# A change to a kernel

A Trainium2 kernel in Tile for eight cores. Each change is traced through the code before it is run; then its result is given, and at the end why.

## The inputs

From the reference program:

~~~python
kernel_name = 'mk_adaln_d1_jaxref_r8_30023c'
~~~

The reference program's inputs, by name, type and shape, before any split over the cores:

~~~text
L0_attn_inputs: bfloat16 [2, 1024, 512]
L0_attn_conv_w: bfloat16 [3, 512, 384]
L0_attn_conv_b: bfloat16 [384]
L0_attn_wq: bfloat16 [128, 16, 64]
L0_attn_bq: bfloat16 [16, 64]
L0_attn_wk: bfloat16 [128, 16, 64]
L0_attn_bk: bfloat16 [16, 64]
L0_attn_wv: bfloat16 [128, 16, 64]
L0_attn_bv: bfloat16 [16, 64]
L0_attn_wo: bfloat16 [16, 64, 128]
L0_attn_bo: bfloat16 [128]
L0_attn_proj_w: bfloat16 [128, 512]
L0_attn_proj_b: bfloat16 [512]
L0_ffn_base_w: bfloat16 [512, 512]
L0_ffn_base_b: bfloat16 [512]
L0_ffn_A: bfloat16 [64, 512]
L0_ffn_B: bfloat16 [16, 512, 64]
L0_ffn_router_w: bfloat16 [16, 512]
L0_c: bfloat16 [2, 512]
L0_wmod: bfloat16 [512, 3072]
~~~

## The kernel

This version passes the check below.

~~~python
import numpy as np
import concourse.bass as bass
from concourse import mybir
BF = mybir.dt.bfloat16
F32 = mybir.dt.float32
OP = mybir.AluOpType
AF = mybir.ActivationFunctionType
AX = mybir.AxisListType
NEG = -1e30
EPS = 1e-5
ALL = ("core_a", "core_b", "hbm")
def input_shard_spec():
    return {
        "L0_wmod": (None, ALL),
        "L0_ffn_B": (ALL, None, None),
        "L0_ffn_base_w": (ALL, None),
    }
def kernel(tc, ins, outs):
    nc = tc.nc
    ins = {k: v[:] for k, v in ins.items()}
    out = outs[0][:].flatten_outer_dims()
    x_d = ins["L0_attn_inputs"].flatten_outer_dims()
    with (
        tc.sbuf_pool(name="w", bufs=1) as wp,
        tc.sbuf_pool(name="a", bufs=2) as ap_,
        tc.psum_pool(name="ps", bufs=1) as pp,
        tc.tile_pool(name="dr", bufs=1, space=bass.MemoryType.DRAM) as dp,
    ):
        def W(name, shape, dt=BF):
            return wp.tile(shape, dt, name=name)
        def PS(tag, shape, dt=F32):
            return pp.tile(shape, dt, name=tag, tag=tag)
        def T(name, shape, dt=BF):
            return ap_.tile(shape, dt, name=name)
        def DR(name, shape, dt=BF):
            return dp.tile(shape, dt, name=name)
        everym = W("everym", [128, 8, 6], F32)
        everw = W("everw", [128, 8, 768])
        every = W("every", [128, 2, 8, 512])
        with tc.collective(
            replica_groups=[list(range(8))], shared_outs=[everym[:], everw[:], every[:]], sems=8
        ) as cc:
            with tc.manual_schedule(engines={mybir.EngineType.PE, mybir.EngineType.SP}):
                build(tc, nc, ins, out, x_d, W, PS, T, DR, everym, everw, every, cc)
def build(tc, nc, ins, out, x_d, W, PS, T, DR, everym, everw, every, cc):
    g = nc.gpsimd
    pe = nc.tensor
    ve = nc.vector
    ac = nc.scalar
    ac.preload_act_table_set("natural_log_exp_and_others")
    c_sb = W("c_sb", [128, 2, 4])
    ac.dma_start(out=c_sb[:], in_=ins["L0_c"].rearrange("b (p k) -> p b k", p=128))
    wm = W("wm", [128, 4, 384])
    wm_d = ins["L0_wmod"].rearrange("(p k) n -> p k n", p=128)
    ac.dma_start(out=wm[:, 0:2], in_=wm_d[:, 0:2])
    pid = nc.sync.partition_id()
    x_sb = W("x_sb", [128, 2, 512])
    for b in range(2):
        nc.sync.dma_start(out=x_sb[:, b], in_=x_d[bass.ds(pid * 256 + b * 128, 128), :])
    nc.sync.dma_start(out=wm[:, 2:4], in_=wm_d[:, 2:4])
    cw = W("cw", [128, 3, 4, 384])
    cw_d = ins["L0_attn_conv_w"].rearrange("t (k p) n -> p t k n", p=128)
    nc.sync.dma_start(out=cw[:, 1], in_=cw_d[:, 1])
    xh = W("xh", [2, 512])
    nc.sync.dma_start(out=xh[0:1, :], in_=x_d[bass.ds((pid * 256 + 2047) % 2048, 1), :])
    nc.sync.dma_start(out=xh[1:2, :], in_=x_d[bass.ds((pid * 256 + 256) % 2048, 1), :])
    tab = np.zeros((8, 8), np.float32)
    tab[:, 0:2] = 1.0
    tab[[0, 4], 0] = 0.0
    tab[[3, 7], 1] = 0.0
    for r in range(8):
        for j in range(3):
            if (3 * r + j) // 4 in (1, 4):
                tab[r, 2 + 2 * j:4 + 2 * j] = 1.0
    tab_d = nc.inline_tensor(tab.reshape(1, 64), name="core_table")
    hm = W("hm", [128, 64], F32)
    ac.dma_start(out=hm[:], in_=tab_d[0:1, :].broadcast_to([128, 64]))
    late_loads = []
    def late(**kw):
        late_loads.append(nc.sync.dma_start(**kw))
    late(out=cw[:, 2], in_=cw_d[:, 2])
    late(out=cw[:, 0], in_=cw_d[:, 0])
    wq = W("wq", [128, 1024])
    wk = W("wk", [128, 1024])
    wv = W("wv", [128, 1024])
    late(out=wq[:], in_=ins["L0_attn_wq"].rearrange("d h e -> d (h e)"))
    late(out=wk[:], in_=ins["L0_attn_wk"].rearrange("d h e -> d (h e)"))
    Bm = W("Bm", [128, 4, 2, 64])
    B_d = ins["L0_ffn_B"].rearrange("e (c p) r -> e p c r", p=128)
    for e in range(2):
        late(out=Bm[:, :, e], in_=B_d[e])
    bw = W("bw", [64, 512])
    late(out=bw[:], in_=ins["L0_ffn_base_w"])
    late(out=wv[:], in_=ins["L0_attn_wv"].rearrange("d h e -> d (h e)"))
    rows = W("rows", [36, 128])
    g.dma_start(out=rows[0:3, :], in_=ins["L0_attn_conv_b"].flatten().rearrange("(c p) -> c p", p=128))
    g.dma_start(out=rows[3:11, :], in_=ins["L0_attn_bq"].rearrange("(c h) e -> c (h e)", h=2))
    g.dma_start(out=rows[11:19, :], in_=ins["L0_attn_bk"].rearrange("(c h) e -> c (h e)", h=2))
    g.dma_start(out=rows[19:27, :], in_=ins["L0_attn_bv"].rearrange("(c h) e -> c (h e)", h=2))
    g.dma_start(out=rows[27:28, :], in_=ins["L0_attn_bo"].flatten().rearrange("(c p) -> c p", p=128))
    g.dma_start(out=rows[28:32, :], in_=ins["L0_ffn_base_b"].flatten().rearrange("(c p) -> c p", p=128))
    g.dma_start(out=rows[32:36, :], in_=ins["L0_attn_proj_b"].flatten().rearrange("(c p) -> c p", p=128))
    a2 = W("a2", [128, 512])
    late(out=a2[0:64, :], in_=ins["L0_ffn_A"])
    late(out=a2[64:128, :], in_=ins["L0_ffn_A"])
    rw = W("rw", [16, 512])
    late(out=rw[:], in_=ins["L0_ffn_router_w"])
    pw = W("pw", [128, 512])
    late(out=pw[:], in_=ins["L0_attn_proj_w"])
    wo = W("wo", [128, 8, 128])
    late(out=wo[:], in_=ins["L0_attn_wo"].rearrange("h e w -> (h e) w").rearrange("(c p) w -> p c w", p=128))
    zero = W("zero", [128, 512])
    ve.memset(zero[:], 0.0)
    def diag(name, val, base=0.0, op=OP.not_equal):
        t = W(name, [128, 128])
        ve.memset(t[:], base)
        g.affine_select(out=t[:], in_=t[:], pattern=[[-1, 128]], compare_op=op, fill=val, base=0, channel_multiplier=1)
        return t
    ident = diag("ident", 1.0)
    nident = diag("nident", -1.0)
    mq = diag("mq", NEG, op=OP.is_ge)
    mk = W("mk", [128, 128])
    ve.memset(mk[:], 0.0)
    g.affine_select(out=mk[:], in_=mk[:], pattern=[[1, 128]], compare_op=OP.is_ge, fill=NEG, base=0, channel_multiplier=-1)
    vaug = [W("vaug%d" % u, [128, 8, 65]) for u in range(4)]
    for u in range(4):
        ve.memset(vaug[u][:, :, 64:65], 1.0)
    epst = W("epst", [128, 1], F32)
    ve.memset(epst[:], EPS)
    def warm(n, cols, tag="o1"):
        ps = PS(tag, [128, 512])
        for _ in range(n):
            pe.matmul(ps[:, 0:cols], zero[:, 0:128], zero[:, 0:cols], start=True, stop=True)
    warm(9, 512)
    region = tc.manual_schedule(engines={mybir.EngineType.DVE})
    region.__enter__()
    pidv = ve.partition_id()
    batch = pidv // 4
    sg = W("sg", [128, 2, 4], F32)
    ac.activation(out=sg[:], in_=c_sb[:], func=AF.Exp, scale=-1.0)
    ve.tensor_scalar(out=sg[:], in0=sg[:], scalar1=1.0, scalar2=None, op0=OP.add)
    ve.reciprocal(out=sg[:], in_=sg[:])
    sc = W("sc", [128, 2, 4])
    ve.tensor_tensor(out=sc[:], in0=sg[:], in1=c_sb[:], op=OP.mult)
    mps = PS("m0", [128, 3, 2])
    for j in range(3):
        for k in range(4):
            pe.matmul(mps[:, j, :], wm[:, k, j * 128:(j + 1) * 128], sc[:, :, k], start=(k == 0), stop=(k == 3))
    def rstd(rs, var, n):
        ac.activation(out=rs, in_=var, func=AF.Ln, bias=epst[0:n])
        ac.activation(out=rs, in_=rs, func=AF.Exp, scale=-0.5)
    def normed(dst, src, mean, rs):
        ve.tensor_scalar(out=dst, in0=src, scalar1=mean, scalar2=rs, op0=OP.subtract, op1=OP.mult)
    warm(4, 256)
    xn = W("xn", [128, 2, 512])
    mvs = []
    msg = W("msg", [128, 6], F32)
    for b in range(2):
        st = T("st", [128, 6], F32)
        mv = T("mv", [128, 2], F32)
        rs = T("rs", [128, 1], F32)
        bn = ve.bn_stats(out=st[:], in_=x_sb[:, b, :])
        if b == 1:
            ve.tensor_tensor(out=msg[:], in0=mps[:].rearrange("p j b -> p (j b)"), in1=hm[:, bass.ds(pidv * 8 + 2, 6)], op=OP.add)
            inc = cc.remote_dma_broadcast_einops(everym[:], msg[:], remote_sem=cc.sems[0], repeat="R p f -> S p R f")
            cc.wait_inc(cc.sems[0], inc, acquire=[everym[:]])
        ve.bn_aggr(out=mv[:], in_=st[:])
        rstd(rs[:], mv[:, 1:2], 128)
        mvs.append((mv, rs))
    tc.add_manual_dep(
        late_loads[0].ins, bn.ins.name,
        mybir.DependencyInfo(mybir.DependencyClass.Sync, mybir.DependencyReason.SCHED_ONLY),
        reason="keeps the DMA queues free for the modulation exchange")
    for b in range(2):
        normed(xn[:, b, :], x_sb[:, b, :], mvs[b][0][:, 0:1], mvs[b][1][:])
    xT = [[PS("s0", [128, 2, 128], BF), PS("s1", [128, 2, 128], BF)], [PS("t0", [128, 2, 128], BF), PS("t1", [128, 2, 128], BF)]]
    def xt(b, k):
        return xT[b][k // 2][:, k % 2, :]
    def x_transpose(b):
        for k in range(4):
            pe.transpose(xt(b, k), xn[:, b, k * 128:(k + 1) * 128], ident[:])
    x_transpose(0)
    ev = everym[:].rearrange("p r (j b) -> p (r j) b", b=2)
    modc = W("modc", [128, 6, 4], F32)
    ve.tensor_copy(out=modc[:].rearrange("p v k -> p (v k)"), in_=ev[:, :, bass.ds(batch, 1)].rearrange("p g o -> p (g o)"))
    hT = W("hT", [128, 4, 258])
    def modulate(b):
        for k in range(4):
            dst = hT[:, k, 1 + b * 128:129 + b * 128]
            if k < 2:
                ve.tensor_scalar(out=dst, in0=xt(b, k), scalar1=modc[:, 1, k:k + 1], scalar2=modc[:, 0, k:k + 1], op0=OP.mult, op1=OP.add)
            else:
                ac.activation(out=dst, in_=xt(b, k), func=AF.Identity, scale=modc[:, 1, k:k + 1], bias=modc[:, 0, k:k + 1])
    modulate(0)
    qkv = [W("qkv%d" % b, [128, 3, 128]) for b in range(2)]
    cps = [None, None]
    def conv(b, t, ks, tag=None):
        if tag:
            cps[b] = PS(tag, [128, 3, 128])
        for k in ks:
            for gq in range(3):
                pe.matmul(
                    cps[b][:, gq, :], cw[:, t, k, gq * 128:(gq + 1) * 128], hT[:, k, t + b * 128:t + b * 128 + 128],
                    start=bool(tag) and k == 0 and gq == 0, stop=False, skip_group_check=True)
    def conv_out(b):
        ve.tensor_tensor(out=qkv[b][:], in0=cps[b][:], in1=cols[:, 0:3].unsqueeze(2).broadcast_to([128, 3, 128]), op=OP.add)
    def ffn_weights():
        wmsg = W("wmsg", [128, 768])
        tw = PS("o0", [128, 768], BF)
        for c in range(4):
            pe.transpose(tw[:, c * 128:(c + 1) * 128], Bm[:, c].rearrange("p e r -> p (e r)"), ident[:])
        for k in range(4):
            pe.transpose(tw[:, 512 + k * 64:576 + k * 64], bw[:, k * 128:(k + 1) * 128], ident[0:64, 0:64])
        ac.mul(wmsg[:, 0:512], tw[:, 0:512], 0.5)
        ac.copy(out=wmsg[:, 512:768], in_=tw[:, 512:768])
        inc = cc.remote_dma_broadcast_einops(everw[:], wmsg[:], remote_sem=cc.sems[1], repeat="R p f -> S p R f")
        cc.wait_inc(cc.sems[1], inc, acquire=[everw[:]])
    gcol = W("gcol", [128, 3, 4])
    grow = W("grow", [128, 2, 512])
    pwg = W("pwg", [128, 512])
    gbb = grow[:, 1]
    bo2 = W("bo2", [128, 1], F32)
    AT = W("AT", [128, 4, 128])
    RT = W("RT", [128, 4, 16])
    def gate_cols():
        gates = modc[:, 2:6:3, :]
        gs = W("gs", [128, 2, 4], F32)
        ga_ = W("ga_", [128, 2, 4], F32)
        gf = W("gf", [128, 2, 4], F32)
        ve.tensor_scalar(out=gs[:], in0=gates, scalar1=0.0, scalar2=2.0, op0=OP.is_ge, op1=OP.mult)
        ve.scalar_tensor_tensor(out=ga_[:], in0=gs[:], scalar=-1.0, in1=gates, op0=OP.add, op1=OP.mult)
        ve.tensor_scalar(out=ga_[:], in0=ga_[:], scalar1=0.25, scalar2=None, op0=OP.max)
        ve.scalar_tensor_tensor(out=gf[:], in0=gs[:], scalar=-1.0, in1=ga_[:], op0=OP.add, op1=OP.mult)
        ve.tensor_copy(out=gcol[:, 0:2], in_=gf[:])
        ve.tensor_tensor(out=gcol[:, 2], in0=gf[:, 0], in1=cols[:, 32:36], op=OP.mult)
    def gate_rows():
        tp = PS("t1", [8, 128], BF)
        pe.transpose(tp[:], gcol[:, 0:2].rearrange("p i k -> p (i k)"), ident[:])
        r8 = W("r8", [8, 128])
        ve.tensor_copy(out=r8[:], in_=tp[:])
        rd = DR("rd", [8, 128])
        nc.sync.dma_start(out=rd[:], in_=r8[:])
        nc.sync.dma_start(
            out=grow[:], in_=rd[:].rearrange("(o i) p -> o (i p)", o=1).broadcast_to([128, 1024]).rearrange("q (i n) -> q i n", i=2))
    def scale_proj():
        ve.tensor_tensor(out=pwg[:], in0=pw[:], in1=grow[:, 0], op=OP.mult)
    def prep_bo():
        ps = PS("m1", [128, 1])
        for c in range(8):
            pe.matmul(ps[:], wo[:, c, :], colb[:, 19 + c:20 + c], start=(c == 0), stop=(c == 7))
        ve.tensor_tensor(out=bo2[:], in0=ps[:], in1=cols[:, 27:28], op=OP.add)
    def prep_router(tag):
        tp = PS(tag, [128, 4, 144], BF)
        for k in range(4):
            pe.transpose(tp[:, k, 0:128], a2[:, k * 128:(k + 1) * 128], ident[:])
        for k in range(4):
            pe.transpose(tp[:, k, 128:144], rw[:, k * 128:(k + 1) * 128], ident[0:16, 0:16])
        ac.copy(out=AT[:], in_=tp[:, :, 0:128])
        ac.copy(out=RT[:], in_=tp[:, :, 128:144])
    qh = [W("qh%d" % u, [128, 4, 128]) for u in range(4)]
    kh = [W("kh%d" % u, [128, 4, 128]) for u in range(4)]
    units = [(b, hf) for b in range(2) for hf in range(2)]
    hps, vps = {}, {}
    def heads(u, tagk, tagq):
        b, hf = units[u]
        for w, src, tag in ((wk, 1, tagk), (wq, 0, tagq)):
            ps = hps[u, src] = PS(tag, [128, 4, 128])
            for i in range(4):
                c = 4 * hf + i
                pe.matmul(ps[:, i, :], w[:, c * 128:(c + 1) * 128], qkv[b][:, src, :], start=True, stop=True)
    def heads_out(u):
        hf = units[u][1]
        bias = cols[:, 11 + 4 * hf:15 + 4 * hf]
        for i in range(4):
            ac.activation(out=kh[u][:, i, :], in_=hps[u, 1][:, i, :], func=AF.Identity, bias=bias[:, i:i + 1])
        bias = cols[:, 3 + 4 * hf:7 + 4 * hf]
        ve.tensor_tensor(out=qh[u][:], in0=hps[u, 0][:], in1=bias.unsqueeze(2).broadcast_to([128, 4, 128]), op=OP.add)
    def v_heads(u, tag):
        b, hf = units[u]
        ps = vps[u] = PS(tag, [128, 512])
        pe.matmul(ps[:], qkv[b][:, 2, :], wv[:, hf * 512:(hf + 1) * 512], start=True, stop=True)
    def v_out(u):
        ac.copy(out=vaug[u][:, :, 0:64], in_=vps[u][:].rearrange("p (h e) -> p h e", e=64))
    OT = [W("OT%d" % u, [128, 4, 128]) for u in range(4)]
    sps, tps, ms, pbs, ops = {}, {}, {}, {}, {}
    def mask_s(u):
        sps[u] = [PS("s%d" % par, [128, 4, 128]) for par in range(2)]
        for par in range(2):
            pe.matmul(sps[u][par][:], ident[:], mq[:].unsqueeze(1).broadcast_to([128, 4, 128]), start=True, stop=False, skip_group_check=True)
    def qk_s(u):
        for i in range(4):
            for par in range(2):
                r = slice(par * 64, par * 64 + 64)
                pe.matmul(sps[u][par][:, i, :], qh[u][r, i, :], kh[u][r, i, :], start=False, stop=True, skip_group_check=True)
        ms[u] = [T("m%d" % par, [128, 4]) for par in range(2)]
        for par in range(2):
            ve.tensor_reduce(out=ms[u][par][:], in_=sps[u][par][:], op=OP.max, axis=AX.X)
    def qk_t(u):
        tps[u] = [PS("t%d" % par, [128, 4, 128]) for par in range(2)]
        for i in range(4):
            for par in range(2):
                r = slice(par * 64, par * 64 + 64)
                pe.matmul(tps[u][par][:, i, :], kh[u][r, i, :], qh[u][r, i, :], start=(i == 0), stop=False, skip_group_check=True)
        if u == 3:
            for par in range(2):
                pe.matmul(tps[u][par][:], ident[:], mk[:].unsqueeze(1).broadcast_to([128, 4, 128]), start=False, stop=False, skip_group_check=True)
    def sub_max(u):
        pbs[u] = [T("p%d" % par, [128, 4, 128]) for par in range(2)]
        for par in range(2):
            t, p = tps[u][par], pbs[u][par]
            for i in range(4):
                pe.matmul(t[:, i, :], ms[u][par][:, i:i + 1].broadcast_to([128, 128]), nident[:], start=False, stop=True, skip_group_check=True)
            ac.activation(out=p[:], in_=t[:], func=AF.Exp, scale=0.125)
            if u == 3:
                continue
            g.affine_select(out=p[:], in_=p[:], pattern=[[0, 4], [1, 128]], compare_op=OP.is_ge, fill=0.0, base=0, channel_multiplier=-1)
    def pv(u):
        tag = "ooot"[u]
        ops[u] = T("o_sb", [128, 4, 2, 64]), [PS(tag + "%d" % par, [128, 4, 65]) for par in range(2)]
        for par in range(2):
            for i in range(4):
                pe.matmul(ops[u][1][par][:, i, :], pbs[u][par][:, i, :], vaug[u][:, 2 * i + par, :], start=True, stop=True)
    def pv_out(u):
        o_sb, o = ops[u]
        rc = [T("rc%d" % par, [128, 4, 1], F32) for par in range(2)]
        for par in range(2):
            ve.reciprocal(out=rc[par][:], in_=o[par][:, :, 64:65])
        for par in range(2):
            ve.tensor_tensor(out=o_sb[:, :, par, :], in0=o[par][:, :, 0:64], in1=rc[par][:].broadcast_to([128, 4, 64]), op=OP.mult)
    def o_t(u):
        tp = ops[u, "T"] = PS("m0", [128, 4, 128], BF)
        for i in range(4):
            pe.transpose(tp[:, i, :], ops[u][0][:, i].rearrange("p a e -> p (a e)"), ident[:])
    def o_t_out(u):
        ac.copy(out=OT[u][:], in_=ops[u, "T"][:])
    out_sb = [[W("out_sb%d%d" % (b, n), [128, 256]) for n in range(2)] for b in range(2)]
    F = [dict(), dict()]
    def f_x(b):
        x1 = F[b]["x1"] = PS("s%d" % b, [128, 512])
        pe.matmul(x1[:], ident[:], x_sb[:, b, :], start=True, stop=False, skip_group_check=True)
        for k in range(4):
            pe.matmul(x1[:, k * 128:(k + 1) * 128], gcol[:, 2, k:k + 1].broadcast_to([128, 128]), ident[:], start=False, stop=False, skip_group_check=True)
    def f_wo(b, hf):
        if hf == 0:
            F[b]["wo"] = PS("m1", [128, 128])
        for c in range(4 * hf, 4 * hf + 4):
            pe.matmul(F[b]["wo"][:], wo[:, c, :], OT[2 * b + hf][:, c % 4, :], start=(c == 0), stop=(c == 7))
    def f_wo_out(b):
        oT = F[b]["oT"] = T("oT", [128, 128])
        ac.activation(out=oT[:], in_=F[b]["wo"][:], func=AF.Identity, bias=bo2[:])
    def f_x1(b):
        pe.matmul(F[b]["x1"][:], F[b]["oT"][:], pwg[:], start=False, stop=True, skip_group_check=True)
    def f_stats(b):
        st = T("st2", [128, 6], F32)
        ve.bn_stats(out=st[:], in_=F[b]["x1"][:])
        mv2 = F[b]["mv"] = T("mv2", [128, 2], F32)
        ve.bn_aggr(out=mv2[:], in_=st[:])
    def f_rstd(b):
        rs = F[b]["rs"] = T("rs2", [128, 1], F32)
        rstd(rs[:], F[b]["mv"][:, 1:2], 128)
    def f_xn(b):
        xn2 = F[b]["xn2"] = T("xn2", [128, 512])
        normed(xn2[:], F[b]["x1"][:], F[b]["mv"][:, 0:1], F[b]["rs"][:])
    def f_h2(b):
        tp = F[b]["h2T"] = [PS("t%d" % kk, [128, 2, 128], BF) for kk in range(2)]
        for k in range(4):
            pe.transpose(tp[k // 2][:, k % 2, :], F[b]["xn2"][:, k * 128:(k + 1) * 128], ident[:])
    def f_h2_out(b):
        tp = F[b]["h2T"]
        h2 = F[b]["h2"] = T("h2", [128, 4, 128])
        for k in (0, 2, 1, 3):
            src = tp[k // 2][:, k % 2, :]
            if k < 2:
                ve.tensor_scalar(out=h2[:, k, :], in0=src, scalar1=modc[:, 4, k:k + 1], scalar2=modc[:, 3, k:k + 1], op0=OP.mult, op1=OP.add)
            else:
                ac.activation(out=h2[:, k, :], in_=src, func=AF.Identity, scale=modc[:, 4, k:k + 1], bias=modc[:, 3, k:k + 1])
    def f_router(b):
        h2 = F[b]["h2"]
        ps = PS(("m0", "t1")[b], [128, 144])
        lg, rp = F[b]["lg"], F[b]["rp"] = ps[:, 0:16], ps[:, 16:144]
        for k in (0, 2, 1, 3):
            pe.matmul(lg, h2[:, k, :], RT[:, k, :], start=(k == 0), stop=(k == 3), skip_group_check=True)
        for k in (0, 2, 1, 3):
            pe.matmul(rp, AT[:, k, :], h2[:, k, :], start=False, stop=(k == 3), skip_group_check=True)
    def f_top(b):
        top = F[b]["top"] = T("top", [128, 8], F32)
        ve.max(out=top[:], in_=F[b]["lg"])
        ngm = F[b]["ngm"] = T("ngm", [128, 1], F32)
        ve.tensor_scalar(out=ngm[:], in0=top[:, 0:1], scalar1=-1.0, scalar2=None, op0=OP.mult)
    def f_exp(b):
        ex = F[b]["ex"] = T("ex", [128, 16], F32)
        ac.activation(out=ex[:], in_=F[b]["lg"], func=AF.Exp, bias=F[b]["ngm"][:])
        resT = F[b]["resT"] = T("resT", [128, 128])
        ac.copy(out=resT[:], in_=F[b]["rp"])
    def f_top2(b):
        k1 = F[b]["k1"] = T("k1", [128, 16], F32)
        ve.tensor_scalar(out=k1[:], in0=F[b]["lg"], scalar1=F[b]["top"][:, 1:2], scalar2=None, op0=OP.is_ge)
        kp = F[b]["kp"] = T("kp", [128, 16], F32)
        ve.tensor_scalar(out=kp[:], in0=k1[:], scalar1=1e-6, scalar2=None, op0=OP.add)
    def f_norm(b):
        dn = F[b]["dn"] = T("dn", [128, 1], F32)
        we = T("we", [128, 16], F32)
        ve.scalar_tensor_tensor(out=we[:], in0=F[b]["ex"][:], scalar=1.0, in1=F[b]["kp"][:], op0=OP.mult, op1=OP.mult, accum_out=dn[:])
        ve.reciprocal(out=dn[:], in_=dn[:])
    def f_combine(b):
        cmb = F[b]["cmb"] = T("cmb", [128, 16])
        ve.scalar_tensor_tensor(out=cmb[:], in0=F[b]["ex"][:], scalar=F[b]["dn"][:], in1=F[b]["k1"][:], op0=OP.mult, op1=OP.mult)
    def f_y_tile(b, n):
        F[b]["y", n] = PS("ot"[b] + "%d" % n, [128, 256])[:]
    def fill(b, n, count):
        for _ in range(count):
            pe.matmul(F[b]["y", n], zero[:, 0:128], zero[:, 0:256], start=True, stop=True)
    def f_base(b, n):
        y = F[b]["y", n]
        for k in range(2):
            pe.matmul(
                y[:, k * 128:(k + 1) * 128], colb[:, 28 + 2 * n + k:29 + 2 * n + k].broadcast_to([128, 128]), ident[:],
                start=(k == 0), stop=False, skip_group_check=True)
        for k in range(4):
            pe.matmul(
                y, F[b]["h2"][:, k, :], everw[:, 4 * n:4 * n + 4, 512 + k * 64:576 + k * 64],
                start=False, stop=False, skip_group_check=True)
    def f_gate(b):
        F[b]["cp"] = [PS("m%d" % hf, [128, 4, 128]) for hf in range(2)]
        for hf in range(2):
            for jj in range(4):
                for i in range(2):
                    e = 8 * hf + 2 * jj + i
                    pe.matmul(F[b]["cp"][hf][64 * i:64 * i + 64, jj, :], F[b]["cmb"][:, e:e + 1].broadcast_to([128, 64]), ident[:], start=True, stop=True)
    def f_gate_out(b, hf):
        G = F[b]["G", hf] = T("G%d" % hf, [128, 4, 128])
        rb = F[b]["resT"][:].unsqueeze(1).broadcast_to([128, 4, 128])
        ve.tensor_tensor(out=G[:], in0=F[b]["cs", hf][:], in1=rb, op=OP.mult)
    def f_gate_copy(b, hf):
        cs = F[b]["cs", hf] = T("cs%d" % hf, [128, 4, 128])
        ac.copy(out=cs[:], in_=F[b]["cp"][hf][:])
    def f_y(b, n):
        for j in range(8):
            pe.matmul(
                F[b]["y", n], F[b]["G", j // 4][:, j % 4, :], everw[:, j, n * 256:(n + 1) * 256],
                start=False, stop=(j == 7), skip_group_check=True)
    def f_out(b, n):
        cs = slice(n * 256, (n + 1) * 256)
        yg = T("yg", [128, 256], F32)
        ve.tensor_tensor(out=yg[:], in0=F[b]["y", n], in1=gbb[:, cs], op=OP.mult)
        ve.tensor_tensor(out=out_sb[b][n][:], in0=yg[:], in1=F[b]["x1"][:, cs], op=OP.add)
    x_transpose(1)
    conv(0, 1, (0, 2, 1, 3), "m0")
    modulate(1)
    xnh = W("xnh", [2, 512])
    sth = W("sth", [2, 6], F32)
    mvh = W("mvh", [2, 2], F32)
    rsh = W("rsh", [2, 1], F32)
    ve.bn_stats(out=sth[:], in_=xh[:])
    ve.bn_aggr(out=mvh[:], in_=sth[:])
    rstd(rsh[:], mvh[:, 1:2], 2)
    normed(xnh[:], xh[:], mvh[:, 0:1], rsh[:])
    conv(1, 1, (0, 2, 1, 3), "o1")
    conv(0, 2, range(4))
    tph = PS("m1", [128, 4, 2], BF)
    for k in range(4):
        pe.transpose(tph[:, k, :], xnh[:, k * 128:(k + 1) * 128], ident[0:2, 0:2])
    tpb = PS("o0", [128, 36], BF)
    pe.transpose(tpb[:], rows[:], ident[0:36, 0:36])
    th = W("th", [128, 4, 2], F32)
    ve.tensor_tensor(out=th[:], in0=tph[:], in1=modc[:, 1].unsqueeze(2).broadcast_to([128, 4, 2]), op=OP.mult)
    ve.tensor_tensor(out=th[:], in0=th[:], in1=modc[:, 0].unsqueeze(2).broadcast_to([128, 4, 2]), op=OP.add)
    ve.tensor_tensor(out=hT[:, :, 0:258:257], in0=th[:], in1=hm[:, bass.ds(pidv * 8, 2)].unsqueeze(1).broadcast_to([128, 4, 2]), op=OP.mult)
    cols = W("cols", [128, 36], F32)
    ve.tensor_copy(out=cols[:], in_=tpb[:])
    conv(1, 0, range(4))
    conv(0, 0, range(4))
    conv_out(0)
    gate_cols()
    region.__exit__(None, None, None)
    colb = W("colb", [128, 36])
    conv(1, 2, range(4))
    heads(0, "m1", "t1")
    heads_out(0)
    conv_out(1)
    prep_router("o1")
    mask_s(0)
    v_heads(0, "o0")
    qk_s(0)
    heads(1, "m0", "m1")
    v_heads(1, "o1")
    heads_out(1)
    v_out(0)
    v_out(1)
    gate_rows()
    qk_t(0)
    v_heads(2, "o0")
    sub_max(0)
    v_out(2)
    mask_s(1)
    qk_s(1)
    ve.tensor_copy(out=colb[:], in_=cols[:])
    heads(2, "m0", "m1")
    heads_out(2)
    qk_t(1)
    v_heads(3, "o1")
    ffn_weights()
    sub_max(1)
    v_out(3)
    mask_s(2)
    qk_s(2)
    heads(3, "m0", "m1")
    heads_out(3)
    qk_t(2)
    pv(0)
    sub_max(2)
    pv_out(0)
    mask_s(3)
    qk_s(3)
    scale_proj()
    pv(1)
    pv_out(1)
    qk_t(3)
    o_t(0)
    o_t_out(0)
    prep_bo()
    sub_max(3)
    with tc.manual_schedule(engines={mybir.EngineType.DVE, mybir.EngineType.Activation}):
        f_x(0)
        pv(2)
        pv_out(2)
        o_t(1)
        o_t_out(1)
        pv(3)
        f_wo(0, 0)
        f_wo(0, 1)
        f_wo_out(0)
        pv_out(3)
        f_x(1)
        o_t(2)
        o_t_out(2)
        f_x1(0)
        f_stats(0)
        f_y_tile(0, 0)
        f_y_tile(0, 1)
        f_wo(1, 0)
        o_t(3)
        o_t_out(3)
        f_rstd(0)
        f_xn(0)
        fill(0, 0, 5)
        f_wo(1, 1)
        f_wo_out(1)
        fill(0, 0, 3)
        f_x1(1)
        f_stats(1)
        f_h2(0)
        f_h2_out(0)
        f_rstd(1)
        f_xn(1)
        fill(0, 1, 5)
        f_router(0)
        f_top(0)
        f_exp(0)
        f_top2(0)
        f_norm(0)
        f_combine(0)
        f_base(0, 0)
        f_h2(1)
        f_h2_out(1)
        f_gate(0)
        f_base(0, 1)
        f_router(1)
        f_gate_copy(0, 0)
        f_top(1)
        f_exp(1)
        f_top2(1)
        f_gate_out(0, 0)
        f_gate_copy(0, 1)
        f_norm(1)
        f_combine(1)
        f_gate_out(0, 1)
        f_y_tile(1, 0)
        f_base(1, 0)
        f_y(0, 0)
        f_gate(1)
        f_y(0, 1)
        f_gate_copy(1, 0)
        f_gate_copy(1, 1)
        f_gate_out(1, 0)
        f_gate_out(1, 1)
        f_out(0, 0)
        f_y_tile(1, 1)
        f_base(1, 1)
        f_out(0, 1)
        f_y(1, 0)
        f_y(1, 1)
        f_out(1, 0)
        f_out(1, 1)
    pieces = []
    for b in range(2):
        parts = b + 1
        for n in range(2):
            for q in range(parts):
                pieces.append((b, slice(n * 256, (n + 1) * 256), n, slice(q * (128 // parts), (q + 1) * (128 // parts)), cc.sems[2 + len(pieces)]))
    outv = out.rearrange("(r b p) d -> b p r d", r=8, b=2)
    for arm in tc.SwitchCoreId([mybir.EngineType.Pool, mybir.EngineType.SP], n=128):
        if arm.logical % 8 != 0:
            for b, cs, n, pr, sem in pieces:
                cc.remote_dma_broadcast_einops(every[pr, b, :, cs], out_sb[b][n][pr, :], remote_sem=sem, repeat="R p f -> S p R f")
            for b, cs, n, pr, sem in pieces:
                cc.wait_inc(sem, 14, acquire=[every[pr, b, :, cs]])
        else:
            for b, cs, n, pr, sem in pieces:
                if pr.start == 0:
                    nc.sync.dma_start(out=out[b * 128:(b + 1) * 128, cs], in_=out_sb[b][n][:])
                cc.wait_inc(sem, 14, acquire=[every[pr, b, :, cs]])
                nc.sync.dma_start(out=outv[b][pr, 1:8, cs], in_=every[pr, b, 1:8, cs])
~~~

## The check

Each version is built for the chip and then run in the instruction-level simulator with its race detector on. The run must end, and the outputs must be finite and agree with the reference within bounds. A version can fail by a data race, a semaphore race, a deadlock, NaN or inf, wrong values, a read of memory that it has not written, or a refusal by the build. The simulator fills memory that was never written with NaN and refuses most reads of bytes that still belong to an earlier tile. Tile gives a tile its slot at its first write; tiles of one tag take their slots in the order in which the code first writes them, while other ready work may be reordered; a deadlock over slots is found when the kernel is built. The race detector takes semaphore waits and drains, with what follows from them, as order. Queue order serves between TensorE's matmuls and transposes, except in the row-tile case below; on another engine it does not order a compute instruction's write after an earlier compute instruction's read, whatever the distance. It also counts as data races, when nothing orders them, two engines on one PSUM bank and 32-partition quadrant, reads included; two matmuls from different row tiles of one tiling mode into one bank and quadrant; and two Pool instructions in which different Q7 cores both read or both write the same 16 partitions, the cores being counted from each operand's start partition. A wait on an engine's compute instruction covers its earlier compute instructions. Most reads of SBUF or PSUM bytes last written under another tensor's name are refused, padding included.

## Change 1, to the kernel above

~~~diff
--- before.py
+++ after.py
@@ -206,13 +206,13 @@
         ve.tensor_tensor(out=qkv[b][:], in0=cps[b][:], in1=cols[:, 0:3].unsqueeze(2).broadcast_to([128, 3, 128]), op=OP.add)
     def ffn_weights():
         wmsg = W("wmsg", [128, 768])
-        tw = PS("o0", [128, 768], BF)
+        tw = PS("o1", [128, 768], BF)
         for c in range(4):
             pe.transpose(tw[:, c * 128:(c + 1) * 128], Bm[:, c].rearrange("p e r -> p (e r)"), ident[:])
         for k in range(4):
             pe.transpose(tw[:, 512 + k * 64:576 + k * 64], bw[:, k * 128:(k + 1) * 128], ident[0:64, 0:64])
-        ac.mul(wmsg[:, 0:512], tw[:, 0:512], 0.5)
-        ac.copy(out=wmsg[:, 512:768], in_=tw[:, 512:768])
+        ve.tensor_scalar(out=wmsg[:, 0:512], in0=tw[:, 0:512], scalar1=0.5, scalar2=None, op0=OP.mult)
+        ve.tensor_copy(out=wmsg[:, 512:768], in_=tw[:, 512:768])
         inc = cc.remote_dma_broadcast_einops(everw[:], wmsg[:], remote_sem=cc.sems[1], repeat="R p f -> S p R f")
         cc.wait_inc(cc.sems[1], inc, acquire=[everw[:]])
     gcol = W("gcol", [128, 3, 4])
@@ -234,10 +234,10 @@
         ve.tensor_copy(out=gcol[:, 0:2], in_=gf[:])
         ve.tensor_tensor(out=gcol[:, 2], in0=gf[:, 0], in1=cols[:, 32:36], op=OP.mult)
     def gate_rows():
-        tp = PS("t1", [8, 128], BF)
+        tp = PS("m0", [8, 128], BF)
         pe.transpose(tp[:], gcol[:, 0:2].rearrange("p i k -> p (i k)"), ident[:])
         r8 = W("r8", [8, 128])
-        ve.tensor_copy(out=r8[:], in_=tp[:])
+        ac.copy(out=r8[:], in_=tp[:])
         rd = DR("rd", [8, 128])
         nc.sync.dma_start(out=rd[:], in_=r8[:])
         nc.sync.dma_start(
@@ -245,7 +245,7 @@
     def scale_proj():
         ve.tensor_tensor(out=pwg[:], in0=pw[:], in1=grow[:, 0], op=OP.mult)
     def prep_bo():
-        ps = PS("m1", [128, 1])
+        ps = PS("o1", [128, 1])
         for c in range(8):
             pe.matmul(ps[:], wo[:, c, :], colb[:, 19 + c:20 + c], start=(c == 0), stop=(c == 7))
         ve.tensor_tensor(out=bo2[:], in0=ps[:], in1=cols[:, 27:28], op=OP.add)
@@ -327,8 +327,8 @@
             ve.reciprocal(out=rc[par][:], in_=o[par][:, :, 64:65])
         for par in range(2):
             ve.tensor_tensor(out=o_sb[:, :, par, :], in0=o[par][:, :, 0:64], in1=rc[par][:].broadcast_to([128, 4, 64]), op=OP.mult)
-    def o_t(u):
-        tp = ops[u, "T"] = PS("m0", [128, 4, 128], BF)
+    def o_t(u, tag="m0"):
+        tp = ops[u, "T"] = PS(tag, [128, 4, 128], BF)
         for i in range(4):
             pe.transpose(tp[:, i, :], ops[u][0][:, i].rearrange("p a e -> p (a e)"), ident[:])
     def o_t_out(u):
@@ -385,22 +385,20 @@
     def f_top(b):
         top = F[b]["top"] = T("top", [128, 8], F32)
         ve.max(out=top[:], in_=F[b]["lg"])
+        k1 = F[b]["k1"] = T("k1", [128, 16], F32)
+        ve.tensor_scalar(out=k1[:], in0=F[b]["lg"], scalar1=top[:, 1:2], scalar2=None, op0=OP.is_ge)
         ngm = F[b]["ngm"] = T("ngm", [128, 1], F32)
         ve.tensor_scalar(out=ngm[:], in0=top[:, 0:1], scalar1=-1.0, scalar2=None, op0=OP.mult)
     def f_exp(b):
         ex = F[b]["ex"] = T("ex", [128, 16], F32)
         ac.activation(out=ex[:], in_=F[b]["lg"], func=AF.Exp, bias=F[b]["ngm"][:])
+    def f_res(b):
         resT = F[b]["resT"] = T("resT", [128, 128])
         ac.copy(out=resT[:], in_=F[b]["rp"])
-    def f_top2(b):
-        k1 = F[b]["k1"] = T("k1", [128, 16], F32)
-        ve.tensor_scalar(out=k1[:], in0=F[b]["lg"], scalar1=F[b]["top"][:, 1:2], scalar2=None, op0=OP.is_ge)
-        kp = F[b]["kp"] = T("kp", [128, 16], F32)
-        ve.tensor_scalar(out=kp[:], in0=k1[:], scalar1=1e-6, scalar2=None, op0=OP.add)
     def f_norm(b):
         dn = F[b]["dn"] = T("dn", [128, 1], F32)
         we = T("we", [128, 16], F32)
-        ve.scalar_tensor_tensor(out=we[:], in0=F[b]["ex"][:], scalar=1.0, in1=F[b]["kp"][:], op0=OP.mult, op1=OP.mult, accum_out=dn[:])
+        ve.scalar_tensor_tensor(out=we[:], in0=F[b]["k1"][:], scalar=1e-6, in1=F[b]["ex"][:], op0=OP.add, op1=OP.mult, accum_out=dn[:])
         ve.reciprocal(out=dn[:], in_=dn[:])
     def f_combine(b):
         cmb = F[b]["cmb"] = T("cmb", [128, 16])
@@ -478,116 +476,113 @@
     heads(0, "m1", "t1")
     heads_out(0)
     conv_out(1)
-    prep_router("o1")
+    ffn_weights()
+    prep_router("o0")
     mask_s(0)
-    v_heads(0, "o0")
+    gate_rows()
     qk_s(0)
-    heads(1, "m0", "m1")
-    v_heads(1, "o1")
+    heads(1, "m1", "m0")
     heads_out(1)
+    v_heads(0, "o1")
+    v_heads(1, "o0")
     v_out(0)
     v_out(1)
-    gate_rows()
     qk_t(0)
-    v_heads(2, "o0")
     sub_max(0)
-    v_out(2)
     mask_s(1)
     qk_s(1)
     ve.tensor_copy(out=colb[:], in_=cols[:])
     heads(2, "m0", "m1")
     heads_out(2)
     qk_t(1)
-    v_heads(3, "o1")
-    ffn_weights()
+    v_heads(2, "o0")
     sub_max(1)
-    v_out(3)
+    v_out(2)
+    pv(0)
+    pv_out(0)
     mask_s(2)
     qk_s(2)
-    heads(3, "m0", "m1")
+    heads(3, "m1", "m0")
     heads_out(3)
     qk_t(2)
-    pv(0)
+    pv(1)
+    o_t(0, "m1")
+    o_t_out(0)
+    scale_proj()
     sub_max(2)
-    pv_out(0)
     mask_s(3)
     qk_s(3)
-    scale_proj()
-    pv(1)
     pv_out(1)
-    qk_t(3)
-    o_t(0)
-    o_t_out(0)
-    prep_bo()
-    sub_max(3)
     with tc.manual_schedule(engines={mybir.EngineType.DVE, mybir.EngineType.Activation}):
-        f_x(0)
-        pv(2)
-        pv_out(2)
-        o_t(1)
+        qk_t(3)
+        o_t(1, "m0")
         o_t_out(1)
-        pv(3)
         f_wo(0, 0)
+        prep_bo()
+        v_heads(3, "o0")
+        v_out(3)
+        sub_max(3)
         f_wo(0, 1)
         f_wo_out(0)
-        pv_out(3)
-        f_x(1)
-        o_t(2)
-        o_t_out(2)
+        f_x(0)
         f_x1(0)
         f_stats(0)
+        pv(2)
+        f_rstd(0)
+        pv_out(2)
+        f_xn(0)
+        f_x(1)
+        pv(3)
+        pv_out(3)
+        f_h2(0)
+        o_t(2)
         f_y_tile(0, 0)
         f_y_tile(0, 1)
+        o_t_out(2)
+        f_h2_out(0)
         f_wo(1, 0)
-        o_t(3)
-        o_t_out(3)
-        f_rstd(0)
-        f_xn(0)
-        fill(0, 0, 5)
-        f_wo(1, 1)
-        f_wo_out(1)
-        fill(0, 0, 3)
-        f_x1(1)
-        f_stats(1)
-        f_h2(0)
-        f_h2_out(0)
-        f_rstd(1)
-        f_xn(1)
-        fill(0, 1, 5)
         f_router(0)
         f_top(0)
+        o_t(3, "t0")
+        o_t_out(3)
+        f_wo(1, 1)
         f_exp(0)
-        f_top2(0)
+        f_wo_out(1)
         f_norm(0)
         f_combine(0)
         f_base(0, 0)
+        f_x1(1)
+        f_res(0)
+        f_stats(1)
+        f_rstd(1)
+        f_gate(0)
+        f_base(0, 1)
+        f_gate_copy(0, 0)
+        f_xn(1)
+        f_gate_copy(0, 1)
+        f_gate_out(0, 0)
+        f_gate_out(0, 1)
         f_h2(1)
         f_h2_out(1)
-        f_gate(0)
-        f_base(0, 1)
+        f_y(0, 0)
         f_router(1)
-        f_gate_copy(0, 0)
+        f_y(0, 1)
+        f_y_tile(1, 0)
+        f_base(1, 0)
         f_top(1)
         f_exp(1)
-        f_top2(1)
-        f_gate_out(0, 0)
-        f_gate_copy(0, 1)
+        f_out(0, 0)
+        f_res(1)
         f_norm(1)
         f_combine(1)
-        f_gate_out(0, 1)
-        f_y_tile(1, 0)
-        f_base(1, 0)
-        f_y(0, 0)
+        f_out(0, 1)
         f_gate(1)
-        f_y(0, 1)
         f_gate_copy(1, 0)
         f_gate_copy(1, 1)
         f_gate_out(1, 0)
         f_gate_out(1, 1)
-        f_out(0, 0)
         f_y_tile(1, 1)
         f_base(1, 1)
-        f_out(0, 1)
         f_y(1, 0)
         f_y(1, 1)
         f_out(1, 0)
~~~

### Trace

1. The diff, in order.
   - `ffn_weights`: `tw` moves from tag o0 to o1, and its two evacuations go from ACT to DVE.
   - `gate_rows`: `tp` moves from t1 to m0, and its copy goes to ACT.
   - `prep_bo`: m1 to o1.
   - `o_t`: gains a tag argument.
   - `f_top`: now writes `k1`. `f_res` is split out of `f_exp`; `f_top2` and `kp` are gone; `f_norm` uses `k1` plus 1e-6.
   - Main sequence: reordered, `fill` calls dropped, tags swapped in `heads(1)` and `heads(3)`, and `qk_t(3)` to `sub_max(3)` moved into the DVE/ACT manual region.

2. `ffn_weights` operands. `tw` is [128,768] bf16, 1536 bytes, within one 2 KiB bank. DVE reads it as its only tensor input and writes bf16 to SBUF. The Trainium skill's PSUM page allows a VectorE read of any dtype and one PSUM input. The scalar 0.5 keeps the value that `ac.mul` gave. Legal.

3. Could the earlier exchange on `cc.sems[1]` hang? `wmsg` needs `Bm`, `bw` and `ident`, all produced before the call, and o1 free of `cps[1]`, which `conv_out(1)` reads. Every core issues its broadcast before its own `cc.wait_inc(cc.sems[1], inc, ...)`. A core's send therefore needs no peer's everw message, only the earlier `sems[0]` exchange, which keeps its place. The increment and semaphore are the same. `everw` is first read in `f_base(0, 0)`, after the acquire. No cycle.

4. `gate_rows`. Tag m0 held `cps[0]`, last read by `conv_out(0)`, earlier in the code. `gcol` is written by `gate_cols`, also earlier. ACT copies [8,128] bf16 from PSUM to SBUF `r8`; the two SP DMAs follow through `rd`, with the same data dependencies. `grow` is read by `scale_proj` later. Closed by data flow.

5. Slots before the manual region, for tags m1, m0, o1, o0 and t1.
   - m1: `tph`, `heads(0)` K (`heads_out(0)`), `heads(1)` K, `heads(2)` Q, `heads(3)` K, then `o_t(0, "m1")`.
   - m0: `cps[0]`, `gate_rows` tp, `heads(1)` Q, `heads(2)` K, `heads(3)` Q.
   - o1: `cps[1]`, `tw`, `v_heads(0)`, `pv(0)`, `pv(1)`.
   - o0: `tpb`, `prep_router`, `v_heads(1)`, `v_heads(2)`, `pv(0)`, `pv(1)`.
   - t1: xT, `heads(0)` Q, `qk_t(0)`, and on.

   Each evacuation is written before the next PE user: `heads_out(3)` before `o_t(0)`, `v_out(2)` before `pv(0)`, `pv_out(0)` before `pv(1)`. PE never waits on a reader that needs a later PE instruction.

6. SBUF rings of two. `pbs[2]` needs `pbs[0]` freed by `pv(0)`, which stands before `sub_max(2)`; `pbs[3]` needs `pv(1)`, before `sub_max(3)`. `o_sb` for u=2 is first written in `pv_out(2)`, after `o_t(0)`; for u=3 in `pv_out(3)`, after `o_t(1)`. `ms[3]` needs `sub_max(1)`, earlier. No build-time cycle here.

7. Slots in the region.
   - m0: `o_t(1)`, `o_t(2)`, `f_router(0)`, `f_gate(0)`, `f_gate(1)`.
   - m1: `o_t(0)`, wo(0), wo(1), then the two gates.
   - o1: `pv(1)`, `prep_bo`, `pv(2)`, y(0,1).
   - o0: `pv(1)`, `v_heads(3)`, `pv(2)`, y(0,0).
   - t0: `qk_t(3)`, `pv(3)`, h2T(0), `o_t(3, "t0")`, h2T(1), y(1,0).
   - t1: `qk_t(3)`, `pv(3)`, h2T(0), h2T(1), `f_router(1)`, y(1,1).

   `f_y_tile(0, 0)` is called early, but the slot is taken at the first write in `f_base(0, 0)`, after `pv_out(2)`.

8. Do three fixed orders cross?
   - ACT: `o_t_out(1)`, `v_out(3)`, exps of `sub_max(3)`, `f_wo_out(0)`, `f_rstd(0)`, `o_t_out(2)`, `f_h2_out(0)`, `o_t_out(3)`, `f_exp(0)`, `f_wo_out(1)`, `f_res(0)`, `f_rstd(1)`.
   - DVE: `bo2`, `f_stats(0)`, `pv_out(2)`, `f_xn(0)`, `pv_out(3)`, `f_h2_out(0)`, `f_top(0)`, `f_norm(0)`.
   - PE: prep, `v_heads(3)`, `sub_max(3)`, `f_wo(0, 1)`, `f_x1(0)`, `pv(2)`, `pv(3)`, `f_h2(0)`, `o_t(2)`, `f_wo(1, 0)`, `f_router(0)`, `o_t(3)`, `f_wo(1, 1)`.

   `f_h2(0)` needs `f_xn(0)` and `pv_out(3)`; neither needs later PE work. `f_wo_out(0)` needs `bo2`, whose matmuls precede. `f_gate(0)` waits for `f_res(0)` to free m0; ahead of it on ACT are `o_t_out(3)`, `f_exp(0)` and `f_wo_out(1)`, fed by PE work already issued. For b=1, y(1,1) waits for `f_res(1)`, written before `f_base(1, 1)`, and `f_gate(1)` waits on `f_gate_copy(0, 1)`. All follow one sequence.

9. Did `fill` initialise anything? `f_base` has `start=(k == 0)` on columns 0:128; the PSUM page says this clears the written-bits of the whole bank, so k=1 without start overwrites columns 128:256. The full-width matmuls then add. The b=1 tiles depend on the same rule. Stale data cannot enter.

10. Open groups. `f_wo(0, 0)` leaves m1 open while `prep_bo` (o1), `v_heads(3)` (o0) and `sub_max(3)` (t0, t1) run; other banks, so its bits survive to `f_wo(0, 1)`. `f_wo(1, 0)` likewise with the router in m0 and `o_t(3)` in t0. In `f_router`, `rp` still relies on the start of `lg`. Sums stay right.

11. Two engines on one bank: DVE reads `lg` in `f_top(0)`, ACT in `f_exp(0)` and `f_res(0)`. `f_exp` needs `ngm`, written after `k1`, so DVE's reads come first. In `f_h2_out`, DVE takes t0 and ACT t1. The PSUM tile dependencies by bank cover the remainder. Row tiles: the half-array `bw` transposes enter o1 only after `conv_out(1)` frees it, and `v_heads(0)` waits for DVE's reads. Ordered.

12. Arithmetic: `f_norm` gives (k1 + 1e-6)·ex, formerly ex·(k1 + 1e-6); `dn` is the same sum. No reader of `kp` remains. `resT` is written by `f_res` before `f_gate_out` in both halves. `vaug[3]` is filled by `v_out(3)` before `pv(3)`, and `colb` is copied before `prep_bo`.

13. Weighing: no fault found. The riskiest new access is `o_t(3, "t0")`, squeezed between h2T(0) and h2T(1); `f_h2_out(0)` before it and `o_t_out(3)` before `f_h2(1)` close it. The forecast is a pass, with residual doubt over the build's slot scheduling.

Verdict before the run: it passes the check (chance of passing: 85 in 100).

### Result

The version passed the check.

## Why change 1 passed

A near version deadlocked:

~~~text
concourse.bass_interp.DeadlockException: Deadlock detected!
Tile m0_838 (needed by I-839, InstMatmult from kernel.py::333) is waiting for a slot of tag 'm0' (without tag= or offset=, a tile's tag is its name) of pool 'ps' (bufs=1); all of that tag's slots are held by m0_823.
If the tiles on a line above must be live at the same time, raise bufs= for their tag or give some of them another tag.
Core 0, ins I-840, InstMatmult from kernel.py::333 deadlocked waiting for instruction I-839, InstMatmult from kernel.py::333 to start in instruction I-840
[cut]
~~~

From that version to this one:

~~~diff
--- before.py
+++ after.py
@@ -544,5 +544,5 @@
         f_router(0)
         f_top(0)
-        o_t(3, "m0")
+        o_t(3, "t0")
         o_t_out(3)
         f_wo(1, 1)
~~~

The easiest place to break is the slot that `o_t(3, "t0")` takes. `ps` has `bufs=1`, and PE, DVE and ACT run in written order there. `t0` is held by the first h2T(0) tile, whose readers are the DVE operations of `f_h2_out(0)` (`if k < 2`). They stand before `o_t(3, "t0")`, and what they need comes earlier on every engine. `o_t_out(3)` then empties the tile before `f_h2(1)` needs the tag.

In the near version `o_t(3, "m0")` is the next PE work after `f_router(0)`, whose b=0 tile is also `m0`. That tile is read by `f_top(0)`, then on ACT by `f_exp(0)` and `f_res(0)`, and both ACT readers stand behind `o_t_out(3)`. So `o_t(3)` waits for the slot, the slot for ACT, and ACT for `o_t(3)`. The message says this of the tag: m0_838, needed by I-839, waits while m0_823 holds `m0`. It places I-839 at kernel.py::333, which by the hunk header at 327 is the `pe.transpose` line of `o_t`. The one call of `o_t` that differs is `o_t(3)`, so m0_838 is its tile, and m0_823 is the router tile, the last `m0` tile written before it.

The rule comes from the message and the code: with one slot per tag, inside a manually ordered region, an earlier tile's readers must not stand, on their own engine, behind work that needs the new tile. Build-time detection means nothing of the near version reached a chip.

The trace in hindsight. The forecast was right. Steps 7 and 8 decided it: step 7 lists `t0` as h2T(0), `o_t(3, "t0")`, h2T(1), and step 8 puts `o_t_out(3)` ahead of `f_exp(0)` and `f_res(0)` on ACT, the order that makes `m0` impossible and `t0` safe. Step 13 names that access and its closing lines. No step that the verdict rests on proved false; step 11 has `f_res(0)` read `lg`, but it reads `rp`, in the same bank, so the order it finds still holds. Step 7 leaves out tags s0 and s1, where `f_x(0)` and `f_x(1)` follow the reductions of `qk_s(3)`. The residual doubt over the build's slot scheduling is settled by the result. The chip itself was not run.

To carry over. When a PSUM tile in a one-slot tag is given another tag inside a manually ordered region, check that every reader of that tag's current holder stands, on its own engine, before any instruction that needs the new tile.
